# A change to a kernel

A Trainium2 kernel in raw Bass. Each change is traced through the code before it is run; then its result is given, and at the end why.

## The inputs

From the reference program:

~~~python
kernel_name = 'mk_adaln_ffn_d1_seqx_r4_2280d0'
~~~

The reference program's inputs, by name, type and shape:

~~~text
x: float32 [64, 64, 512]
cond_2048: float32 [64, 512]
L0_cond_coupling: float32 [512, 512]
L0_cond_bias: float32 [512]
L0_ffn_gate_w: float32 [8, 512]
L0_ffn_gate_bias: float32 [8]
L0_ffn_shared_gw: float32 [1408, 512]
L0_ffn_shared_dw: float32 [512, 704]
L0_ffn_up_w: float32 [8, 704, 512]
L0_ffn_down_w: float32 [8, 512, 352]
~~~

## The kernel

This version passes the check below. Parts that the changes do not touch are left out, as marked.

~~~python
from contextlib import ExitStack
import numpy as np
import concourse.bass as bass
from concourse import mybir
F32 = mybir.dt.float32
F16 = mybir.dt.float16
I32 = mybir.dt.int32
ACT = mybir.ActivationFunctionType
ALU = mybir.AluOpType
AXIS = mybir.AxisListType
P = 128
B, T, N = 64, 64, 512
NC = N // P
E = 8
H = 352
TOKENS = B * T
TILES = TOKENS // P
STEPS = P // B
STAGES = 4
GS = STEPS * STAGES
UP = NC * 2 * H
HK = [(k, min(P, H - k)) for k in range(0, H, P)]
WC = UP + len(HK) * N
DT, EPS, ALPHA, BETA, CLAMP = 0.01, 0.08, 0.7, 0.8, 20.0
STEP = [DT / 2, DT / 2, DT, DT / 6]
SW = 2.0 ** 8
SX = 2.0 ** 11
ST = 2.0 ** 15
SH = 2.0 ** 4
ROW = N + 1 + E
IOW = 16 * -(-ROW // 16)
REGION = TOKENS + P
NO_ROWS = E * REGION
TAGS = 4
SLOTS = (TOKENS * 2 + E * (P - 1)) // P + 1
GROUPS = (2,) * 16
FIRST_OF = [sum(GROUPS[:g]) for g in range(len(GROUPS) + 1)]
GM = max(GROUPS)
assert FIRST_OF[-1] == TILES
def full_tiles(tiles):
    return -(-(2 * P * tiles - E * (P - 1)) // P)
def group_of(tile):
    return sum(first <= tile for first in FIRST_OF[1:])
def listed_groups(n):
    return sum(first < n - 1 for first in FIRST_OF[1:])
PIECES = [(c, min(N, UP - c), P) for c in range(0, UP, N)] + [(UP + k * N, N, HK[k][1]) for k in range(len(HK))]
PT = 2 * len(PIECES)
FIRST = NC + 1
WTILES = (E + 2) // 2
STG = 3
PIECES_OF = (3,2,2,2,2,3,2,2)
PIECES_AT = [range(sum(PIECES_OF[:i]), sum(PIECES_OF[:i + 1])) for i in range(GS)]
BY_POOL = [n in [at[-1] for at in PIECES_AT] for n in range(PT)]
assert PT % STG == 0
SPLIT_LATE = (0, 5, 6)
ROUTE_FIRST = [((), (), (), (), ()),
               ((0,), (1,), (2,), (3,), (4,)),
               ((5,), (6,), (7,), (8,), (9,)),
# ... lines 59 to 63 left out
ROUTE_SECOND = [((), (), (), (25,), (26,)),
# ... lines 65 to 71 left out
ROUTE_LAST = [((), (), (), (), ()),
# ... lines 73 to 79 left out
NROUTE, ENTER = 44, 33
def route_of(tile):
    if tile == TILES:
        return len(GROUPS) - 1, ROUTE_LAST
    if tile in FIRST_OF[1:]:
        return group_of(tile - 1), ROUTE_FIRST
    if tile - 1 in FIRST_OF[1:]:
        return group_of(tile - 2), ROUTE_SECOND
    return None
X_AT, X0 = [], [0]
for n in range(TILES + 1):
    ready = full_tiles(FIRST_OF[listed_groups(n)])
    X_AT.append(2 if n > WTILES and ready >= X0[n] + (3 if n == TILES else 2) else 0)
    X0.append(X0[n] + X_AT[n])
XTILE = X_AT.index(2)
assert all(X_AT[XTILE:])
XFIRST = X0[TILES + 1]
JOBS0 = [0, 0]
JOB_OF = []
# ... lines 99 to 103 left out
    def __init__(self, tile, jobs=None, xjobs=None):
        self.tile = tile
        self.jobs0 = JOBS0[tile] if jobs is None else jobs
        self.x0 = X0[tile] if xjobs is None else xjobs
    def tiles(self, per, off=0, local=0):
        return per * (self.tile + off) + local
    def jobs(self, j):
        return self.jobs0 + j
    def xjobs(self, x, per=1, local=0):
        return per * (self.x0 + x) + local
ENDING = Pos(TILES)
def tail_pos(it):
    return Pos(TILES + 1, JOBS0[TILES + 1] + 2 * it, XFIRST + 2 * it)
NTAIL = (SLOTS - XFIRST) // 2
assert SLOTS % 2 == 0
def build(nc, drive, cond, rows, coupling, bias, gate, gate_bias, up, down, out, xs):
    with ExitStack() as ctx:
        def sb(name, shape, dt=F32):
            return ctx.enter_context(nc.sbuf_tensor(name, shape, dt))
        def pb(name, shape, dt=F32):
            return ctx.enter_context(nc.psum_tensor(name, shape, dt))
        w = sb("w", [P, E + 2, 2, WC], F16)
        cw = sb("cw", [P, 2, NC, N], F16)
        gw = sb("gw", [P, 2, NC, E], F16)
        gb = sb("gb", [P, E])
# ... lines 129 to 137 left out
        qp = sb("qp", [P, 2, NC, P], F16)
        hid = sb("hid", [P, H])
        ht = sb("ht", [P, 2, len(HK), P], F16)
        io = sb("io", [P, 2, GM, IOW])
        res = sb("res", [P, N])
        x_t = [sb(f"x_t{i}", [P, 2 * NC, P], F16) for i in range(2)]
        y = [sb(f"y{i}", [P, N]) for i in range(2)]
        ident = sb("ident", [P, P])
        upper = sb("upper", [P, P], F16)
        ones = sb("ones", [P, P], F16)
# ... lines 148 to 150 left out
        fresh, upto, first_at, away, here = (sb(k, [P, E]) for k in "fresh upto first_at away here".split())
        unit = sb("unit", [P, E])
        steps_of = sb("steps_of", [P, GM])
        best, which, part = (sb(k, [P, GM]) for k in "best which part".split())
# ... lines 155 to 158 left out
        cols = sb("cols", [P, 6 + TAGS])
# ... lines 160 to 174 left out
        tanh, cube = tanh_bank[:, 0], tanh_bank[:, 1]
        RANK, TOTAL, LIST = 0, GM * E, GM * E + E
        names = ("blank cond_in consts_in consts set_up zeroed bias_rdy "
                 "w_in0 w_in1 w_in2 w_in3 w_in4 w_hi w_lo w_scaled w_lo_pool "
                 "tanh_rdy th_rdy tl_rdy sq_rdy rk_mm cubic_rdy base_rdy next_raw q_rdy "
                 "v_rdy w_rdy p_rdy p0_rdy half_base ref_rdy ref2_rdy z_rdy third_rdy drv_in0 drv_in1 d_rdy "
                 "qsum psum1 psum3 psum3a psum4 qh_rdy qp_rdy "
                 "up_mm sg_rdy h_rdy ht_mm hth_rdy hts_rdy y_mm lg_mm sc_rdy route "
                 "chosen_rdy rank_mm idx_rdy list_rdy list_mm todo_rdy "
                 "rows_rdy tags_rdy sending sent10 sent11 sent20 sent21 stored res_in res_rdy "
                 "x_t_in0 x_t_in1 tag_in0 tag_in1 tag_in2 tag_in3 y_rdy y_free fill_rdy fill_in filled_up").split()
        s = {n: ctx.enter_context(nc.semaphore(n)) for n in names}
        stage_buf = [x_t[0][:].rearrange("p a c -> p (a c)").bitcast(F32), y[0][:],
                     x_t[1][:].rearrange("p a c -> p (a c)").bitcast(F32)]
        def all_sent(eng, groups):
            for odd in range(2):
                tiles = sum(GROUPS[odd:groups:2])
                if tiles:
                    eng.wait_ge(s[f"sent1{odd}"], 16 * tiles)
                    eng.wait_ge(s[f"sent2{odd}"], 16 * tiles)
        def p_ready(eng, pos, i):
            k, st = i % STAGES, i // STAGES
            if k == 0:
                eng.wait_ge(s["p0_rdy"], pos.tiles(STEPS, 0, st + 1))
            else:
                eng.wait_ge(s["p_rdy"], pos.tiles(3 * STEPS, 0, 3 * st + k))
        def piece(pos, n):
            which, (c, cols, pp) = n // len(PIECES), PIECES[n % len(PIECES)]
            e = which + (2 * (pos.tile - 1) if pos.tile else E)
            h0 = HK[(c - UP) // N][0] if c >= UP else 0
            src = up[e, :, c:c + cols] if c < UP else down[e, h0:h0 + pp, :]
            return src, pp, cols, w[0:pp, e, 0, c:c + cols], w[0:pp, e, 1, c:c + cols]
        def split_wait(eng, pos, n):
            if n < 0 and pos.tile == 0:
                eng.wait_ge(s["w_lo"], STG + n + 1)
                return
            off, n = (0, n) if n >= 0 else (-1, n + PT)
            upto = sum(BY_POOL[m] == BY_POOL[n] for m in range(n + 1))
            if BY_POOL[n]:
                eng.wait_ge(s["w_lo_pool"], pos.tiles(sum(BY_POOL), off, upto))
            else:
                eng.wait_ge(s["w_lo"], pos.tiles(PT - sum(BY_POOL), off, FIRST + upto))
        def all_split(eng, tiles):
            eng.wait_ge(s["w_lo"], FIRST + tiles * (PT - sum(BY_POOL)) if tiles else NC)
            if tiles:
                eng.wait_ge(s["w_lo_pool"], tiles * sum(BY_POOL))
        def piece_load(eng, pos, n):
            src, pp, cols, _, _ = piece(pos, n)
            b = n % STG
            split_wait(eng, pos, n - STG)
            eng.dma_start(stage_buf[b][0:pp, 0:cols], src).then_inc(s[f"w_in{b}"], 16)
        def piece_hi(eng, pos, n):
            _, pp, cols, hi, _ = piece(pos, n)
            b = n % STG
            eng.wait_ge(s[f"w_in{b}"], pos.tiles(PT // STG * 16, 0, 16 * (n // STG + 2)))
            eng.activation(hi, stage_buf[b][0:pp, 0:cols], ACT.Copy, scale=SW).then_inc(s["w_hi"], 1)
            if BY_POOL[n]:
                eng.activation(stage_buf[b][0:pp, 0:cols], stage_buf[b][0:pp, 0:cols], ACT.Copy,
                               scale=SW).then_inc(s["w_scaled"], 1)
        def piece_lo(eng, pos, n):
            _, pp, cols, hi, lo = piece(pos, n)
            b = n % STG
            if BY_POOL[n]:
                eng.wait_ge(s["w_scaled"], pos.tiles(sum(BY_POOL), 0, sum(BY_POOL[:n + 1])))
                eng.tensor_tensor(lo, stage_buf[b][0:pp, 0:cols], hi, ALU.subtract).then_inc(s["w_lo_pool"], 1)
                return
            eng.wait_ge(s["w_hi"], pos.tiles(PT, 0, FIRST + n + 1))
            eng.scalar_tensor_tensor(lo, stage_buf[b][0:pp, 0:cols], SW, hi, ALU.mult,
                                     ALU.subtract).then_inc(s["w_lo"], 1)
        first_buf = stage_buf + [qp[:].rearrange("p a b c -> p (a b c)").bitcast(F32), hid[:]]
        first_pieces = [(coupling[:, k, :], N, cw[:, 0, k, :], cw[:, 1, k, :]) for k in range(NC)]
        first_pieces.append((gate, NC * E, gw[:, 0].rearrange("p a b -> p (a b)"), gw[:, 1].rearrange("p a b -> p (a b)")))
        block = ctx.enter_context(nc.Block())
        @block.sync
        def _(sp):
            sp.dma_start(q[0][:], cond).then_inc(s["cond_in"], 16)
            for n, (src, cols, _, _) in enumerate(first_pieces):
                sp.dma_start(first_buf[n][:, 0:cols], src).then_inc(s[f"w_in{n}"], 16)
            sp.dma_start(bias_sb[:], bias).then_inc(s["consts_in"], 16)
            sp.dma_start(gb[:], gate_bias.rearrange("(a n) -> a n", a=1).to_broadcast([P, E])).then_inc(s["consts_in"], 16)
            for t in range(STEPS):
                sp.dma_start(drv[t][:], drive[t]).then_inc(s[f"drv_in{t}"], 16)
            sp.wait_ge(s["zeroed"], 1)
            sp.dma_start(out[TOKENS:TOKENS + P, :], res[:]).then_inc(s["blank"], 16)
            sp.wait_ge(s["set_up"], 1)
            sp.dma_start(xs[NO_ROWS:NO_ROWS + P, :], io[:, 0, 0, 0:ROW]).then_inc(s["stored"], 16)
            def drive_in(pos, st):
                t = pos.tiles(STEPS, 0, st + STEPS)
                sp.wait_ge(s["qsum"], pos.tiles(3 * STEPS, 0, 3 * st + 2))
                sp.dma_start(drv[st][:], drive[t]).then_inc(s[f"drv_in{st}"], 16)
            def expert_rows_in(pos, x, row):
                slot = pos.xjobs(x)
                if slot >= 2:
                    sp.wait_ge(s["up_mm"], JOB_OF[slot - 2] + 1)
                sp.dma_start_transpose(x_t[slot % 2][:], xs[bass.ds(row, P), 0:N].bitcast(F16)).then_inc(
                    s[f"x_t_in{slot % 2}"], 16)
# ... lines 271 to 279 left out
            def rows_of_state(pos):
                g = group_of(pos.tile - 1)
                j = pos.tile - 1 - FIRST_OF[g]
                sp.wait_ge(s["qp_rdy"], pos.tiles(STEPS))
                if g >= 2 and j == 0:
                    sp.wait_ge(s[f"sent1{g % 2}"], 16 * sum(GROUPS[g % 2:g:2]))
                    sp.wait_ge(s[f"sent2{g % 2}"], 16 * sum(GROUPS[g % 2:g:2]))
                sp.dma_start_transpose(io[:, g % 2, j, 0:N].bitcast(F16).rearrange("p (c n) -> p c n", n=P),
                                       qp[:].rearrange("p a k t -> p (a k t)")).then_inc(s["rows_rdy"], 16)
# ... lines 289 to 294 left out
            def rows_of(pos, x0, x1):
                return listed(pos, x0, x1, 0, NO_ROWS)
            def experts_of(pos, x0, x1):
                return listed(pos, x0, x1, SLOTS, E - 1)
            def residual_in(pos):
                r0 = pos.tiles(P, -1)
                sp.wait_ge(s["stored"], pos.tiles(16))
                sp.dma_start(res[:], rows[r0:r0 + P, :]).then_inc(s["res_in"], 16)
            def result_out(pos):
                r0 = pos.tiles(P, -1)
                sp.wait_ge(s["res_rdy"], pos.tiles(1))
                sp.dma_start(out[r0:r0 + P, :], res[:]).then_inc(s["stored"], 16)
            def tile_part(pos, chain, weights, ffn, experts, last=False):
                if ffn:
                    rows_of_state(pos)
                if experts:
                    listed_now = listed_groups(pos.tile)
                    sp.wait_ge(s["todo_rdy"], listed_now)
                    row = rows_of(pos, 0, 3 if last else 2)
                    all_sent(sp, listed_now)
                    expert_rows_in(pos, 0, row[0])
                    e = experts_of(pos, 0, 3 if last else 2)
                for i in range(GS):
                    if weights:
                        for n in PIECES_AT[i]:
                            piece_load(sp, pos, n)
                    if ffn and i == 1:
                        residual_in(pos)
                    if chain and i == 3:
                        drive_in(pos, 0)
                    if experts and i == 3:
                        expert_rows_in(pos, 1, row[1])
                        expert_tags_in(pos, 0, row[0], e[0])
                    if ffn and i == 6:
                        result_out(pos)
                    if chain and i == 7:
                        drive_in(pos, 1)
                    if experts and i == 7:
                        expert_tags_in(pos, 1, row[1], e[1])
                    if last and i == 6:
                        all_sent(sp, len(GROUPS))
                        sp.dma_start(io[:, 0, 0, 0:ROW], xs[NO_ROWS:NO_ROWS + P, :]).then_inc(s["fill_in"], 16)
                    if last and i == 7:
                        expert_rows_in(pos, 2, row[2])
                return (row[2], e[2]) if last else None
            for n in range(TILES):
                if n == 1:
                    sp.wait_ge(s["blank"], 16)
                if n == XTILE:
                    all_split(sp, WTILES)
                tile_part(Pos(n), n < TILES - 1, n < WTILES, n > 0, X_AT[n] > 0)
            third_job = tile_part(ENDING, False, False, True, True, True)
            sp.wait_ge(s["todo_rdy"], len(GROUPS))
            pos = tail_pos(0)
            expert_rows_in(pos, 1, rows_of(pos, 1, 2)[1])
            expert_tags_in(pos, 0, *third_job)
            sp.wait_ge(s["filled_up"], 16 * E)
            sp.wait_ge(s["todo_rdy"], len(GROUPS) + 1)
            for it in range(1, NTAIL):
                pos = tail_pos(it)
# ... lines 355 to 364 left out
        def _(pool):
# ... lines 366 to 393 left out
            def stage(pos, i):
                k, st = i % STAGES, i // STAGES
                g, t = pos.tiles(GS, 0, i), pos.tiles(STEPS, 0, st)
                pool.wait_ge(s["q_rdy"], g + 1)
                if k == 0:
                    pool.wait_ge(s["d_rdy"], t + 1)
                    tt(ref[:], q[0][:], drv[st][:], ALU.add).then_inc(s["ref_rdy"], 1)
                p_ready(pool, pos, i)
                tt(vel[:], q[k][:], p[k][:], ALU.subtract).then_inc(s["v_rdy"], 1)
                if k == 2:
                    pool.wait_ge(s["psum1"], t + 1)
                    pool.wait_ge(s["base_rdy"], g + 1)
                if k == 3:
                    tt(p[1][:], p[1][:], p[3][:], ALU.add).then_inc(s["psum3a"], 1)
                    pool.wait_ge(s["psum3a"], t + 1)
                    tt(p[1][:], p[1][:], p[0][:], ALU.subtract).then_inc(s["psum3"], 1)
                else:
                    pool.wait_ge(s["w_rdy"], g + 1)
                    tt(p[k + 1][:], p[0][:], vel[:], ALU.add).then_inc(s["p_rdy"], 1)
                if k == 1:
                    pool.wait_ge(s["half_base"], g + 1)
                    pool.wait_ge(s["ref_rdy"], t + 1)
                    tt(ref[:], ref[:], drv[st][:], ALU.add).then_inc(s["ref2_rdy"], 1)
                    tt(drv[st][:], drv[st][:], q[0][:], ALU.subtract).then_inc(s["z_rdy"], 1)
# ... lines 418 to 426 left out
            def fill_up(experts):
                for e in experts:
                    pool.indirect_dma_start(
                        out=xs[:, :], out_offset=bass.IndirectOffsetOnAxis(ap=fill_idx[:, e:e + 1], axis=0),
                        in_=io[:, 0, 0, 0:ROW], in_offset=None).then_inc(s["filled_up"], 16)
            def add_result(pos, x):
                if pos.x0 + x > 0:
                    pool.wait_ge(s["y_free"], pos.xjobs(x, 16, 0))
                pool.wait_ge(s["y_rdy"], pos.xjobs(x, 1, 1))
                pool.sem_inc(s["sending"], 1)
                pool.indirect_dma_start(
                    out=out[:, :], out_offset=bass.IndirectOffsetOnAxis(ap=tok[pos.xjobs(x) % TAGS][:, 0:1], axis=0),
                    in_=y[pos.xjobs(x) % 2][:], in_offset=None, compute_op=ALU.add).then_inc(s["y_free"], 16)
            def tile_part(pos, chain, weights, before):
                for i in range(GS):
                    if chain:
                        stage(pos, i)
                    if weights:
                        for n in [n for n in PIECES_AT[i] if BY_POOL[n]]:
                            piece_lo(pool, pos, n)
                    if before and i == 0:
                        pool.wait_ge(s["stored"], pos.tiles(16))
                        add_result(pos, -2)
                    if before and i == 2:
                        add_result(pos, -1)
                    if chain and pos.tile - 1 in FIRST_OF[1:] and i in (2, 4):
                        send_rows(group_of(pos.tile - 2), i // 2 - 1)
                    if not chain and i in (5, 6):
                        send_rows(len(GROUPS) - 1, i - 5)
                    if not chain and i == 7:
                        pool.wait_ge(s["fill_in"], 16)
                        pool.wait_ge(s["fill_rdy"], 1)
                        fill_up(range(E // 2))
            for n in range(TILES + 1):
                tile_part(Pos(n), n < TILES, n < WTILES, n > 0 and X_AT[n - 1] > 0)
            pos = tail_pos(0)
            pool.wait_ge(s["stored"], 16 * (TILES + 1))
            add_result(pos, -2)
            fill_up(range(E // 2, E))
# ... lines 466 to 472 left out
        def _(act):
            def tanh_of(pos, i):
                g = pos.tiles(GS, 0, i)
                src = q[i % STAGES]
                act.wait_ge(s["q_rdy"], g + 1)
                act.activation(tanh, src[:], ACT.Tanh).then_inc(s["tanh_rdy"], 1)
                act.wait_ge(s["tanh_rdy"], g + 1)
                act.activation(th[:, 0], tanh, ACT.Copy, scale=ST).then_inc(s["th_rdy"], 1)
                act.activation(cube, src[:], ACT.Square, scale=3.0 ** -0.5).then_inc(s["sq_rdy"], 1)
            def velocity(pos, i):
                g, k = pos.tiles(GS, 0, i), i % STAGES
                act.wait_ge(s["v_rdy"], g + 1)
                act.activation(vel[:], vel[:], ACT.Copy, scale=STEP[k] * EPS * BETA).then_inc(s["w_rdy"], 1)
            def third(pos, st):
                act.wait_ge(s["z_rdy"], pos.tiles(STEPS, 0, st + 1))
                act.activation(drv[st][:], drv[st][:], ACT.Copy, scale=1.0 / 3.0).then_inc(s["third_rdy"], 1)
# ... lines 489 to 492 left out
            def gate_of(pos, j):
                act.wait_ge(s["up_mm"], pos.jobs(j) + 1)
                act.activation(hid[:], ps_g[:, 0:H], ACT.Silu, scale=1.0 / (SW * SX)).then_inc(s["sg_rdy"], 1)
            def hidden_lead(pos, j):
                act.wait_ge(s["ht_mm"], pos.jobs(j) + 1)
                act.activation(ht[:, 0], ps_t[:], ACT.Copy).then_inc(s["hth_rdy"], 1)
            def scores(pos):
                g = group_of(pos.tile - 1)
                m = GROUPS[g] * E
                act.wait_ge(s["lg_mm"], pos.tiles(1))
                act.activation(r["z"][:, 0:m], ps_l[:, 0:m], ACT.Copy, scale=1.0 / (SW * SX))
                act.activation(r["zt"][:, 0:m], ps_l[:, 0:m], ACT.Silu, scale=1.0 / (SW * SX))
                act.activation(r["sc"][:, 0:m], ps_l[:, 0:m], ACT.Tanh, scale=0.5 / (SW * SX)).then_inc(s["sc_rdy"], 1)
            def weighted(pos, x, j):
                act.wait_ge(s["y_mm"], pos.jobs(j) + 1)
                slot = pos.xjobs(x)
                act.wait_ge(s[f"tag_in{slot % TAGS}"], 32 * (slot // TAGS + 1))
                if slot >= 2:
                    act.wait_ge(s["y_free"], 16 * (slot - 1))
                act.activation(y[slot % 2][:], ps_y[:], ACT.Identity, scale=ws[slot % TAGS]).then_inc(s["y_rdy"], 1)
            def tile_part(pos, chain, weights, ffn, experts, before):
                for i in range(GS):
                    if chain and i % STAGES:
                        velocity(pos, i)
                    if before and i == 0:
                        hidden_lead(pos, -1)
                    if ffn and i in (1, 3):
                        gate_of(pos, i // 2)
                    if experts and i in (5, 7):
                        gate_of(pos, i // 2)
                    if ffn and i in (2, 4):
                        hidden_lead(pos, i // 2 - 1)
                    if experts and i == 6:
                        hidden_lead(pos, 2)
                    if chain and i % STAGES == 0:
                        velocity(pos, i)
                    if weights:
                        for n in PIECES_AT[i]:
                            piece_hi(act, pos, n)
                    if chain:
                        tanh_of(pos, i + 1)
                        if i % STAGES == 1:
                            third(pos, i // STAGES)
                        if i % STAGES == STAGES - 1:
                            st = i // STAGES
                            if ffn and st == 0:
                                act.wait_ge(s["rows_rdy"], pos.tiles(16))
                            act.activation(qp[:, 0, :, st * B:(st + 1) * B], q[0][:], ACT.Copy,
                                           scale=SX).then_inc(s["qh_rdy"], 1)
                    if pos.tile in FIRST_OF[1:] and i == 0:
                        scores(pos)
                    if before and i == 1:
                        weighted(pos, -1, -1)
                    if experts and i == 7:
                        weighted(pos, 0, 2)
# ... lines 548 to 552 left out
            for n in range(TILES + 1):
                if n == 1:
                    act.wait_ge(s["stored"], 16)
                tile_part(Pos(n), n < TILES, n < WTILES, n > 0, X_AT[n] > 0, n > 0 and X_AT[n - 1] > 0)
            pos = tail_pos(0)
            hidden_lead(pos, -1)
            for it in range(NTAIL):
# ... lines 560 to 562 left out
        def _(dve):
# ... lines 564 to 576 left out
            def next_tile(pos):
                return Pos(pos.tile + 1)
            def drive_of(pos, st):
                dve.wait_ge(s[f"drv_in{st}"], pos.tiles(16, 0, 16))
                stt(drv[st][:], drv[st][:], DT / 2, bias_sb[:].rearrange("p (c o) -> p c o", o=1).to_broadcast([P, NC, B]),
                    ALU.mult, ALU.add).then_inc(s["d_rdy"], 1)
# ... lines 583 to 641 left out
            def tanh_rest(pos, i):
                dve.wait_ge(s["sq_rdy"], pos.tiles(GS, 0, i + 2))
                stt(th[:, 1], tanh, ST, th[:, 0], ALU.mult, ALU.subtract).then_inc(s["tl_rdy"], 1)
            def state_rest(pos, st, off=0):
                cols = slice(st * B, (st + 1) * B)
                dve.wait_ge(s["qh_rdy"], pos.tiles(STEPS, off, st + 1))
                stt(qp[:, 1, :, cols], q[0][:], SX, qp[:, 0, :, cols], ALU.mult, ALU.subtract).then_inc(s["qp_rdy"], 1)
# ... lines 649 to 657 left out
                def by_tile(t):
                    return t.rearrange("p (a e) -> p a e", e=E)
                def of_token(t):
                    return t[:, 0:m].rearrange("p (a o) -> p a o", o=1).to_broadcast([P, m, E])
                def of_expert(t):
                    return t[:].rearrange("p (o e) -> p o e", o=1).to_broadcast([P, m, E])
# ... lines 664 to 759 left out
            def list_out(nth):
                dve.wait_ge(s["list_mm"], nth)
                dve.tensor_copy(todo[:], ps_n[0:1, LIST:LIST + 2 * SLOTS]).then_inc(s["todo_rdy"], 1)
            def hidden(pos, j):
                dve.wait_ge(s["sg_rdy"], pos.jobs(j) + 1)
                stt(hid[:], ps_u[:, 0:H], SH / (SW * SX), hid[:], ALU.mult, ALU.mult).then_inc(s["h_rdy"], 1)
            def hidden_rest(pos, j):
                dve.wait_ge(s["hth_rdy"], pos.jobs(j) + 1)
                tt(ht[:, 1], ps_t[:], ht[:, 0], ALU.subtract).then_inc(s["hts_rdy"], 1)
            def shared_out(pos):
                dve.wait_ge(s["y_mm"], pos.jobs(1) + 1)
                dve.wait_ge(s["res_in"], pos.tiles(16))
                stt(res[:], ps_y[:], 1.0 / (SW * SH), res[:], ALU.mult, ALU.add).then_inc(s["res_rdy"], 1)
            def tile_part(pos, chain, weights, ffn, experts, before, more):
                g, table = route_of(pos.tile) or (0, ROUTE_LAST)
                routed = route_of(pos.tile) is not None
                for i in range(GS):
                    if chain:
                        base_of(pos, i, ffn)
                    else:
                        if i == 0:
                            end_of_tile(pos)
                        for at in table[i][:2]:
                            routing(g, at)
                    if chain and i == STAGES:
                        state_rest(pos, 0)
                    if ffn and i == 3 or experts and i == 7:
                        hidden(pos, i // 2)
                    if routed:
                        routing(g, table[i][2])
                    if weights:
                        for n in [n for n in PIECES_AT[i] if not BY_POOL[n]][:-1 if i in SPLIT_LATE else None]:
                            piece_lo(dve, pos, n)
                    if ffn and i == 6:
                        shared_out(pos)
                    if chain:
                        next_state(pos, i)
                    if routed:
                        routing(g, table[i][3])
                    if chain:
                        sums(pos, i)
                        if i == 0:
                            drive_of(pos, 1)
                        if i == STAGES and more:
                            drive_of(next_tile(pos), 0)
                    if ffn and i == 1 or experts and i == 5:
                        hidden(pos, i // 2)
                    if weights and i in SPLIT_LATE:
                        piece_lo(dve, pos, [n for n in PIECES_AT[i] if not BY_POOL[n]][-1])
                    if before and i == 0:
                        hidden_rest(pos, -1)
                    if ffn and i in (2, 4):
                        hidden_rest(pos, i // 2 - 1)
                    if experts and i == 6:
                        hidden_rest(pos, 2)
                    if chain:
                        tanh_rest(pos, i)
                    if routed:
                        routing(g, table[i][4])
                    if not chain and i == 5:
                        dve.tensor_scalar(fill_idx[:], count[:], slots_of, None, ALU.add).then_inc(s["fill_rdy"], 1)
# ... lines 821 to 829 left out
            for n in range(TILES + 1):
                if n == 1:
                    dve.wait_ge(s["stored"], 16)
                tile_part(Pos(n), n < TILES, n < WTILES, n > 0, X_AT[n] > 0,
                          n > 0 and X_AT[n - 1] > 0, n < TILES - 1)
            list_out(len(GROUPS))
            pos = tail_pos(0)
            hidden_rest(pos, -1)
            dve.wait_ge(s["todo_rdy"], len(GROUPS))
            dve.tensor_scalar(fresh[:], rem[:], 0.5, None, ALU.is_ge).then_inc(s["route"], 1)
            routing(len(GROUPS), range(ENTER, NROUTE), ENTER - 1)
            tail_part(pos, True)
# ... lines 842 to 844 left out
        def _(pe):
# ... lines 846 to 859 left out
            PAIRS = ((0, 0), (0, 1), (1, 0))
# ... lines 861 to 875 left out
            def turn_of(pos, j):
                pe.wait_ge(s["h_rdy"], pos.jobs(j) + 1)
                for k, (h0, hn) in enumerate(HK):
                    last = pe.transpose(ps_t[0:hn, k], hid[:, h0:h0 + hn], ident[:])
                last.then_inc(s["ht_mm"], 1)
            def down_of(pos, j, weights, first=True, final=True):
                pe.wait_ge(s["hts_rdy"], pos.jobs(j) + 1)
                for k, (_, hn) in enumerate(HK):
                    for a, b in PAIRS:
                        last = mm(ps_y[:], ht[0:hn, a, k], weights(hn, b, UP + k * N, N),
                                  start=first and k == 0 and a == b, stop=final and k == len(HK) - 1 and a == 1)
                last.then_inc(s["y_mm"], 1)
            def shared(a):
                return lambda pp, b, c, n: w[0:pp, E + a, b, c:c + n]
            def expert(e):
                return lambda pp, b, c, n: w[0:pp, bass.ds(e, 1), b, c:c + n].rearrange("p o c -> p (o c)")
            def expert_up(pos, x, j, e):
                slot = pos.xjobs(x)
                pe.wait_ge(s[f"x_t_in{slot % 2}"], 16 * (slot // 2 + 1))
                up_of(pos, j, x_t[slot % 2][:].rearrange("p (a b) c -> p a b c", a=2), expert(e))
            def ranks(g):
                m = GROUPS[g]
                pe.wait_ge(s["tags_rdy"], g + 1)
                for back in range(m):
                    mm(ps_n[:, RANK + back * E:RANK + m * E], (ones if back else upper)[:], chosen[:, 0:(m - back) * E],
# ... lines 901 to 910 left out
            def experts_of(pos, x0, x1=2):
                at, n = pos.xjobs(x0, 1, SLOTS), x1 - x0
                _, found = nc.values_load_multi_w_load_instructions(
                    todo[0:1, at:at + n],
                    engines=[mybir.EngineType.PE], min_val=0, max_val=E - 1)
                return dict(zip(range(x0, x1), found))
            def tile_part(pos, chain, ffn, experts, before, last=False):
                for i in range(GS):
                    if chain:
                        chain_of(pos, i)
                    if ffn and i == 0:
                        if listed_groups(pos.tile):
                            pe.wait_ge(s["todo_rdy"], listed_groups(pos.tile))
                        router(pos)
                        up_of(pos, 0, qp, shared(0))
                        if experts:
                            e = experts_of(pos, -1 if before else 0, 3 if last else 2)
                    if ffn and i == 1:
                        if before:
                            pe.wait_ge(s["y_rdy"], pos.xjobs(-1))
                            down_of(pos, -1, expert(e[-1]))
                        turn_of(pos, 0)
                    if ffn and i == 2:
                        up_of(pos, 1, qp, shared(1))
                    if ffn and i == 3:
                        if before:
                            pe.wait_ge(s["y_rdy"], pos.xjobs(0))
                        down_of(pos, 0, shared(0), final=False)
                        turn_of(pos, 1)
                    if last and i == 3:
                        ranks(group_of(pos.tile - 1))
                    if experts and i == 4:
                        expert_up(pos, 0, 2, e[0])
                    if ffn and i == 5:
                        down_of(pos, 1, shared(1), first=False)
                    if experts and i == 5:
                        turn_of(pos, 2)
                    if experts and i == 6:
                        expert_up(pos, 1, 3, e[1])
                    if experts and i == 7:
                        pe.wait_ge(s["res_rdy"], pos.tiles(1))
                        down_of(pos, 2, expert(e[0]))
                        turn_of(pos, 3)
                    if chain and i == 6 and pos.tile - 1 in FIRST_OF[1:]:
                        list_row(group_of(pos.tile - 2) + 1)
                    if chain and i == 7 and pos.tile in FIRST_OF[1:]:
                        ranks(group_of(pos.tile - 1))
                    if last and i == 7:
                        list_row(group_of(pos.tile - 1) + 1)
                return e if last else None
            def tail_part(pos, e):
                for x in range(2):
                    expert_up(pos, x, x, e[x])
                    pe.wait_ge(s["y_rdy"], pos.xjobs(x - 1))
                    down_of(pos, x - 1, expert(e[x - 1]))
                    turn_of(pos, x)
            pe.wait_ge(s["set_up"], 1)
            for n in range(TILES):
                if n in (0, 1, XTILE):
                    all_split(pe, min(n, WTILES))
                tile_part(Pos(n), True, n > 0, X_AT[n] > 0, n > 0 and X_AT[n - 1] > 0)
            e = tile_part(ENDING, False, True, True, True, True)
            pos = tail_pos(0)
            e = {x - 2: number for x, number in e.items()}
            expert_up(pos, 0, 0, e[0])
            pe.wait_ge(s["todo_rdy"], len(GROUPS))
            e.update(experts_of(pos, 1))
            pe.wait_ge(s["y_rdy"], pos.xjobs(-1))
            down_of(pos, -1, expert(e[-1]))
            turn_of(pos, 0)
# ... lines 981 to 993 left out
def kernel(x, cond_2048, L0_cond_coupling, L0_cond_bias, L0_ffn_gate_w, L0_ffn_gate_bias, L0_ffn_shared_gw,
# ... lines 995 to 997 left out
    def split(a, n):
        return np.ascontiguousarray(a.reshape(n, P, -1).transpose(1, 0, 2))
# ... lines 1000 to 1005 left out
        half = slice(i * H, (i + 1) * H)
# ... lines 1007 to 1020 left out
    aps = [nc.dram_tensor(n, a.shape, F32, kind="ExternalInput").ap() for n, a in arrays.items()]
    out = nc.dram_tensor("result", (TOKENS + P, N), F32, kind="ExternalOutput").ap()
    xs = nc.dram_tensor("expert_rows", (NO_ROWS + P, ROW), F32, kind="Internal").ap()
# ... lines 1024 to 1027 left out
~~~

## The check

Each version is built for the chip and then run in the instruction-level simulator with its race detector on. The run must end, and the outputs must be finite and agree with the reference within bounds. A version can fail by a data race, a semaphore race, a deadlock, NaN or inf, wrong values, a read of memory that it has not written, or a refusal by the build. The simulator fills memory that was never written with NaN and refuses most reads of bytes that still belong to an earlier tile.

## Change 1, to the kernel above

~~~diff
--- before.py
+++ after.py
@@ -43,16 +43,25 @@
     return sum(first <= tile for first in FIRST_OF[1:])
 def listed_groups(n):
     return sum(first < n - 1 for first in FIRST_OF[1:])
-PIECES = [(c, min(N, UP - c), P) for c in range(0, UP, N)] + [(UP + k * N, N, HK[k][1]) for k in range(len(HK))]
-PT = 2 * len(PIECES)
 FIRST = NC + 1
-WTILES = (E + 2) // 2
-STG = 3
-PIECES_OF = (3,2,2,2,2,3,2,2)
-PIECES_AT = [range(sum(PIECES_OF[:i]), sum(PIECES_OF[:i + 1])) for i in range(GS)]
-BY_POOL = [n in [at[-1] for at in PIECES_AT] for n in range(PT)]
-assert PT % STG == 0
-SPLIT_LATE = (0, 5, 6)
+PIECES = [(2 * H, P)] * NC + [(N, hn) for _, hn in HK]
+PIECE_AT = [2 * sum(cols for cols, _ in PIECES[:n]) for n in range(len(PIECES))]
+W16 = 2 * WC
+AHEAD = 3 * 2 * N
+PER = len(PIECES)
+NP = (E + 2) * PER
+BY_POOL = [n % PER >= (NC if n < 2 * PER else PER // 2) for n in range(NP)]
+HI_AT = {}
+for n in range(NP):
+    g = (2, 2, 3, 3, 4, 4, 4, 5, 5, 5, 6, 6, 6, 7, 7, 7)[n] if n < 16 else GS + n - 16
+    HI_AT.setdefault(g, []).append(n)
+LO_AT = {g + (g >= GS): at for g, at in HI_AT.items()}
+LOAD_AT = {}
+for e in range(E):
+    g = max(1, PER * e - 3)
+    LOAD_AT[g] = (e, True)
+    LOAD_AT[g + 2] = (e, False)
+XFIRST_TILE = max(LO_AT) // GS + 1
 ROUTE_FIRST = [((), (), (), (), ()),
                ((0,), (1,), (2,), (3,), (4,)),
                ((5,), (6,), (7,), (8,), (9,)),
@@ -89,7 +98,7 @@
 X_AT, X0 = [], [0]
 for n in range(TILES + 1):
     ready = full_tiles(FIRST_OF[listed_groups(n)])
-    X_AT.append(2 if n > WTILES and ready >= X0[n] + (3 if n == TILES else 2) else 0)
+    X_AT.append(2 if n >= XFIRST_TILE and ready >= X0[n] + (3 if n == TILES else 2) else 0)
     X0.append(X0[n] + X_AT[n])
 XTILE = X_AT.index(2)
 assert all(X_AT[XTILE:])
@@ -122,7 +131,9 @@
             return ctx.enter_context(nc.sbuf_tensor(name, shape, dt))
         def pb(name, shape, dt=F32):
             return ctx.enter_context(nc.psum_tensor(name, shape, dt))
-        w = sb("w", [P, E + 2, 2, WC], F16)
+        arena = sb("arena", [P, (E + 2) * W16 + AHEAD], F16)
+        w = arena[:, 0:(E + 2) * W16].rearrange("p (e c) -> p e c", c=W16)
+        late = [arena[:, (E + 2) * W16 + i * 2 * N:(E + 2) * W16 + (i + 1) * 2 * N] for i in range(3)]
         cw = sb("cw", [P, 2, NC, N], F16)
         gw = sb("gw", [P, 2, NC, E], F16)
         gb = sb("gb", [P, E])
@@ -140,8 +151,8 @@
         ht = sb("ht", [P, 2, len(HK), P], F16)
         io = sb("io", [P, 2, GM, IOW])
         res = sb("res", [P, N])
-        x_t = [sb(f"x_t{i}", [P, 2 * NC, P], F16) for i in range(2)]
-        y = [sb(f"y{i}", [P, N]) for i in range(2)]
+        x_t = [late[i].rearrange("p (c t) -> p c t", t=P) for i in range(2)]
+        y = [late[2].bitcast(F32), sb("y1", [P, N])]
         ident = sb("ident", [P, P])
         upper = sb("upper", [P, P], F16)
         ones = sb("ones", [P, P], F16)
@@ -175,6 +186,8 @@
         tanh, cube = tanh_bank[:, 0], tanh_bank[:, 1]
         RANK, TOTAL, LIST = 0, GM * E, GM * E + E
         names = ("blank cond_in consts_in consts set_up zeroed bias_rdy "
+                 "w_up0 w_up1 w_up2 w_up3 w_up4 w_up5 w_up6 w_up7 w_up8 w_up9 "
+                 "w_down0 w_down1 w_down2 w_down3 w_down4 w_down5 w_down6 w_down7 w_down8 w_down9 "
                  "w_in0 w_in1 w_in2 w_in3 w_in4 w_hi w_lo w_scaled w_lo_pool "
                  "tanh_rdy th_rdy tl_rdy sq_rdy rk_mm cubic_rdy base_rdy next_raw q_rdy "
                  "v_rdy w_rdy p_rdy p0_rdy half_base ref_rdy ref2_rdy z_rdy third_rdy drv_in0 drv_in1 d_rdy "
@@ -184,8 +197,7 @@
                  "rows_rdy tags_rdy sending sent10 sent11 sent20 sent21 stored res_in res_rdy "
                  "x_t_in0 x_t_in1 tag_in0 tag_in1 tag_in2 tag_in3 y_rdy y_free fill_rdy fill_in filled_up").split()
         s = {n: ctx.enter_context(nc.semaphore(n)) for n in names}
-        stage_buf = [x_t[0][:].rearrange("p a c -> p (a c)").bitcast(F32), y[0][:],
-                     x_t[1][:].rearrange("p a c -> p (a c)").bitcast(F32)]
+        first_buf = [half.bitcast(F32) for half in late]
         def all_sent(eng, groups):
             for odd in range(2):
                 tiles = sum(GROUPS[odd:groups:2])
@@ -198,50 +210,46 @@
                 eng.wait_ge(s["p0_rdy"], pos.tiles(STEPS, 0, st + 1))
             else:
                 eng.wait_ge(s["p_rdy"], pos.tiles(3 * STEPS, 0, 3 * st + k))
-        def piece(pos, n):
-            which, (c, cols, pp) = n // len(PIECES), PIECES[n % len(PIECES)]
-            e = which + (2 * (pos.tile - 1) if pos.tile else E)
-            h0 = HK[(c - UP) // N][0] if c >= UP else 0
-            src = up[e, :, c:c + cols] if c < UP else down[e, h0:h0 + pp, :]
-            return src, pp, cols, w[0:pp, e, 0, c:c + cols], w[0:pp, e, 1, c:c + cols]
-        def split_wait(eng, pos, n):
-            if n < 0 and pos.tile == 0:
-                eng.wait_ge(s["w_lo"], STG + n + 1)
+        def piece(n):
+            e, k = divmod(n, PER)
+            cols, pp = PIECES[k]
+            at = e * W16 + PIECE_AT[k]
+            raw = arena[0:pp, at + AHEAD:at + AHEAD + 2 * cols].bitcast(F32)
+            return raw, arena[0:pp, at:at + cols], arena[0:pp, at + cols:at + 2 * cols]
+        def up_load(eng, e):
+            at = e * W16 + AHEAD
+            eng.dma_start(arena[:, at:at + 2 * UP].bitcast(F32), up[e - 2 if e >= 2 else E + e]).then_inc(s[f"w_up{e}"], 16)
+        def down_load(eng, e):
+            if e == E + 1:
+                eng.wait_ge(s["w_lo"], FIRST)
+            for k, (h0, hn) in enumerate(HK):
+                eng.dma_start(piece(e * PER + NC + k)[0], down[e - 2 if e >= 2 else E + e, h0:h0 + hn, :]).then_inc(
+                    s[f"w_down{e}"], 16)
+        def split_until(eng, n):
+            eng.wait_ge(s["w_lo"], FIRST + n - sum(BY_POOL[:n]))
+            if sum(BY_POOL[:n]):
+                eng.wait_ge(s["w_lo_pool"], sum(BY_POOL[:n]))
+        def piece_hi(eng, n):
+            raw, hi, _ = piece(n)
+            e, k = divmod(n, PER)
+            if k == 0:
+                eng.wait_ge(s[f"w_up{e}"], 16)
+            if k == NC:
+                eng.wait_ge(s[f"w_down{e}"], 16 * len(HK))
+            split_until(eng, max(n - 1, 0))
+            eng.activation(hi, raw, ACT.Copy, scale=SW).then_inc(s["w_hi"], 1)
+        def piece_scaled(eng, n):
+            raw, _, _ = piece(n)
+            eng.activation(raw, raw, ACT.Copy, scale=SW).then_inc(s["w_scaled"], 1)
+        def piece_lo(eng, n):
+            raw, hi, lo = piece(n)
+            if BY_POOL[n]:
+                eng.wait_ge(s["w_scaled"], sum(BY_POOL[:n + 1]))
+                eng.tensor_tensor(lo, raw, hi, ALU.subtract).then_inc(s["w_lo_pool"], 1)
                 return
-            off, n = (0, n) if n >= 0 else (-1, n + PT)
-            upto = sum(BY_POOL[m] == BY_POOL[n] for m in range(n + 1))
-            if BY_POOL[n]:
-                eng.wait_ge(s["w_lo_pool"], pos.tiles(sum(BY_POOL), off, upto))
-            else:
-                eng.wait_ge(s["w_lo"], pos.tiles(PT - sum(BY_POOL), off, FIRST + upto))
-        def all_split(eng, tiles):
-            eng.wait_ge(s["w_lo"], FIRST + tiles * (PT - sum(BY_POOL)) if tiles else NC)
-            if tiles:
-                eng.wait_ge(s["w_lo_pool"], tiles * sum(BY_POOL))
-        def piece_load(eng, pos, n):
-            src, pp, cols, _, _ = piece(pos, n)
-            b = n % STG
-            split_wait(eng, pos, n - STG)
-            eng.dma_start(stage_buf[b][0:pp, 0:cols], src).then_inc(s[f"w_in{b}"], 16)
-        def piece_hi(eng, pos, n):
-            _, pp, cols, hi, _ = piece(pos, n)
-            b = n % STG
-            eng.wait_ge(s[f"w_in{b}"], pos.tiles(PT // STG * 16, 0, 16 * (n // STG + 2)))
-            eng.activation(hi, stage_buf[b][0:pp, 0:cols], ACT.Copy, scale=SW).then_inc(s["w_hi"], 1)
-            if BY_POOL[n]:
-                eng.activation(stage_buf[b][0:pp, 0:cols], stage_buf[b][0:pp, 0:cols], ACT.Copy,
-                               scale=SW).then_inc(s["w_scaled"], 1)
-        def piece_lo(eng, pos, n):
-            _, pp, cols, hi, lo = piece(pos, n)
-            b = n % STG
-            if BY_POOL[n]:
-                eng.wait_ge(s["w_scaled"], pos.tiles(sum(BY_POOL), 0, sum(BY_POOL[:n + 1])))
-                eng.tensor_tensor(lo, stage_buf[b][0:pp, 0:cols], hi, ALU.subtract).then_inc(s["w_lo_pool"], 1)
-                return
-            eng.wait_ge(s["w_hi"], pos.tiles(PT, 0, FIRST + n + 1))
-            eng.scalar_tensor_tensor(lo, stage_buf[b][0:pp, 0:cols], SW, hi, ALU.mult,
-                                     ALU.subtract).then_inc(s["w_lo"], 1)
-        first_buf = stage_buf + [qp[:].rearrange("p a b c -> p (a b c)").bitcast(F32), hid[:]]
+            eng.wait_ge(s["w_hi"], FIRST + n + 1)
+            eng.scalar_tensor_tensor(lo, raw, SW, hi, ALU.mult, ALU.subtract).then_inc(s["w_lo"], 1)
+        first_buf = first_buf + [qp[:].rearrange("p a b c -> p (a b c)").bitcast(F32), hid[:]]
         first_pieces = [(coupling[:, k, :], N, cw[:, 0, k, :], cw[:, 1, k, :]) for k in range(NC)]
         first_pieces.append((gate, NC * E, gw[:, 0].rearrange("p a b -> p (a b)"), gw[:, 1].rearrange("p a b -> p (a b)")))
         block = ctx.enter_context(nc.Block())
@@ -254,6 +262,9 @@
             sp.dma_start(gb[:], gate_bias.rearrange("(a n) -> a n", a=1).to_broadcast([P, E])).then_inc(s["consts_in"], 16)
             for t in range(STEPS):
                 sp.dma_start(drv[t][:], drive[t]).then_inc(s[f"drv_in{t}"], 16)
+            for e in range(2):
+                up_load(sp, e)
+                down_load(sp, e)
             sp.wait_ge(s["zeroed"], 1)
             sp.dma_start(out[TOKENS:TOKENS + P, :], res[:]).then_inc(s["blank"], 16)
             sp.wait_ge(s["set_up"], 1)
@@ -304,7 +315,7 @@
                 r0 = pos.tiles(P, -1)
                 sp.wait_ge(s["res_rdy"], pos.tiles(1))
                 sp.dma_start(out[r0:r0 + P, :], res[:]).then_inc(s["stored"], 16)
-            def tile_part(pos, chain, weights, ffn, experts, last=False):
+            def tile_part(pos, chain, ffn, experts, last=False):
                 if ffn:
                     rows_of_state(pos)
                 if experts:
@@ -315,9 +326,9 @@
                     expert_rows_in(pos, 0, row[0])
                     e = experts_of(pos, 0, 3 if last else 2)
                 for i in range(GS):
-                    if weights:
-                        for n in PIECES_AT[i]:
-                            piece_load(sp, pos, n)
+                    if pos.tiles(GS, 0, i) in LOAD_AT:
+                        e, is_up = LOAD_AT[pos.tiles(GS, 0, i)]
+                        (up_load if is_up else down_load)(sp, e + 2)
                     if ffn and i == 1:
                         residual_in(pos)
                     if chain and i == 3:
@@ -341,9 +352,9 @@
                 if n == 1:
                     sp.wait_ge(s["blank"], 16)
                 if n == XTILE:
-                    all_split(sp, WTILES)
-                tile_part(Pos(n), n < TILES - 1, n < WTILES, n > 0, X_AT[n] > 0)
-            third_job = tile_part(ENDING, False, False, True, True, True)
+                    split_until(sp, NP)
+                tile_part(Pos(n), n < TILES - 1, n > 0, X_AT[n] > 0)
+            third_job = tile_part(ENDING, False, True, True, True)
             sp.wait_ge(s["todo_rdy"], len(GROUPS))
             pos = tail_pos(0)
             expert_rows_in(pos, 1, rows_of(pos, 1, 2)[1])
@@ -437,13 +448,13 @@
                 pool.indirect_dma_start(
                     out=out[:, :], out_offset=bass.IndirectOffsetOnAxis(ap=tok[pos.xjobs(x) % TAGS][:, 0:1], axis=0),
                     in_=y[pos.xjobs(x) % 2][:], in_offset=None, compute_op=ALU.add).then_inc(s["y_free"], 16)
-            def tile_part(pos, chain, weights, before):
+            def tile_part(pos, chain, before):
                 for i in range(GS):
                     if chain:
                         stage(pos, i)
-                    if weights:
-                        for n in [n for n in PIECES_AT[i] if BY_POOL[n]]:
-                            piece_lo(pool, pos, n)
+                    for n in LO_AT.get(pos.tiles(GS, 0, i), ()):
+                        if BY_POOL[n]:
+                            piece_lo(pool, n)
                     if before and i == 0:
                         pool.wait_ge(s["stored"], pos.tiles(16))
                         add_result(pos, -2)
@@ -458,7 +469,7 @@
                         pool.wait_ge(s["fill_rdy"], 1)
                         fill_up(range(E // 2))
             for n in range(TILES + 1):
-                tile_part(Pos(n), n < TILES, n < WTILES, n > 0 and X_AT[n - 1] > 0)
+                tile_part(Pos(n), n < TILES, n > 0 and X_AT[n - 1] > 0)
             pos = tail_pos(0)
             pool.wait_ge(s["stored"], 16 * (TILES + 1))
             add_result(pos, -2)
@@ -510,7 +521,7 @@
                 if slot >= 2:
                     act.wait_ge(s["y_free"], 16 * (slot - 1))
                 act.activation(y[slot % 2][:], ps_y[:], ACT.Identity, scale=ws[slot % TAGS]).then_inc(s["y_rdy"], 1)
-            def tile_part(pos, chain, weights, ffn, experts, before):
+            def tile_part(pos, chain, ffn, experts, before):
                 for i in range(GS):
                     if chain and i % STAGES:
                         velocity(pos, i)
@@ -526,11 +537,15 @@
                         hidden_lead(pos, 2)
                     if chain and i % STAGES == 0:
                         velocity(pos, i)
-                    if weights:
-                        for n in PIECES_AT[i]:
-                            piece_hi(act, pos, n)
+                    for n in HI_AT.get(pos.tiles(GS, 0, i), ()):
+                        piece_hi(act, n)
+                        if pos.tile == 0 and BY_POOL[n]:
+                            piece_scaled(act, n)
                     if chain:
                         tanh_of(pos, i + 1)
+                        for n in HI_AT.get(pos.tiles(GS, 0, i), ()):
+                            if pos.tile > 0 and BY_POOL[n]:
+                                piece_scaled(act, n)
                         if i % STAGES == 1:
                             third(pos, i // STAGES)
                         if i % STAGES == STAGES - 1:
@@ -553,7 +568,7 @@
             for n in range(TILES + 1):
                 if n == 1:
                     act.wait_ge(s["stored"], 16)
-                tile_part(Pos(n), n < TILES, n < WTILES, n > 0, X_AT[n] > 0, n > 0 and X_AT[n - 1] > 0)
+                tile_part(Pos(n), n < TILES, n > 0, X_AT[n] > 0, n > 0 and X_AT[n - 1] > 0)
             pos = tail_pos(0)
             hidden_lead(pos, -1)
             for it in range(NTAIL):
@@ -770,7 +785,7 @@
                 dve.wait_ge(s["y_mm"], pos.jobs(1) + 1)
                 dve.wait_ge(s["res_in"], pos.tiles(16))
                 stt(res[:], ps_y[:], 1.0 / (SW * SH), res[:], ALU.mult, ALU.add).then_inc(s["res_rdy"], 1)
-            def tile_part(pos, chain, weights, ffn, experts, before, more):
+            def tile_part(pos, chain, ffn, experts, before, more):
                 g, table = route_of(pos.tile) or (0, ROUTE_LAST)
                 routed = route_of(pos.tile) is not None
                 for i in range(GS):
@@ -787,9 +802,10 @@
                         hidden(pos, i // 2)
                     if routed:
                         routing(g, table[i][2])
-                    if weights:
-                        for n in [n for n in PIECES_AT[i] if not BY_POOL[n]][:-1 if i in SPLIT_LATE else None]:
-                            piece_lo(dve, pos, n)
+                    if pos.tile == 0:
+                        for n in LO_AT.get(i, ()):
+                            if not BY_POOL[n]:
+                                piece_lo(dve, n)
                     if ffn and i == 6:
                         shared_out(pos)
                     if chain:
@@ -804,8 +820,10 @@
                             drive_of(next_tile(pos), 0)
                     if ffn and i == 1 or experts and i == 5:
                         hidden(pos, i // 2)
-                    if weights and i in SPLIT_LATE:
-                        piece_lo(dve, pos, [n for n in PIECES_AT[i] if not BY_POOL[n]][-1])
+                    if pos.tile > 0:
+                        for n in LO_AT.get(pos.tiles(GS, 0, i), ()):
+                            if not BY_POOL[n]:
+                                piece_lo(dve, n)
                     if before and i == 0:
                         hidden_rest(pos, -1)
                     if ffn and i in (2, 4):
@@ -830,7 +848,7 @@
             for n in range(TILES + 1):
                 if n == 1:
                     dve.wait_ge(s["stored"], 16)
-                tile_part(Pos(n), n < TILES, n < WTILES, n > 0, X_AT[n] > 0,
+                tile_part(Pos(n), n < TILES, n > 0, X_AT[n] > 0,
                           n > 0 and X_AT[n - 1] > 0, n < TILES - 1)
             list_out(len(GROUPS))
             pos = tail_pos(0)
@@ -885,10 +903,15 @@
                         last = mm(ps_y[:], ht[0:hn, a, k], weights(hn, b, UP + k * N, N),
                                   start=first and k == 0 and a == b, stop=final and k == len(HK) - 1 and a == 1)
                 last.then_inc(s["y_mm"], 1)
+            def w_at(b, c):
+                if c < UP:
+                    k, at = divmod(c, 2 * H)
+                    return PIECE_AT[k] + b * 2 * H + at
+                return PIECE_AT[NC + (c - UP) // N] + b * N
             def shared(a):
-                return lambda pp, b, c, n: w[0:pp, E + a, b, c:c + n]
+                return lambda pp, b, c, n: w[0:pp, a, w_at(b, c):w_at(b, c) + n]
             def expert(e):
-                return lambda pp, b, c, n: w[0:pp, bass.ds(e, 1), b, c:c + n].rearrange("p o c -> p (o c)")
+                return lambda pp, b, c, n: w[0:pp, 2:][0:pp, bass.ds(e, 1), w_at(b, c):w_at(b, c) + n].rearrange("p o c -> p (o c)")
             def expert_up(pos, x, j, e):
                 slot = pos.xjobs(x)
                 pe.wait_ge(s[f"x_t_in{slot % 2}"], 16 * (slot // 2 + 1))
@@ -966,8 +989,12 @@
                     turn_of(pos, x)
             pe.wait_ge(s["set_up"], 1)
             for n in range(TILES):
-                if n in (0, 1, XTILE):
-                    all_split(pe, min(n, WTILES))
+                if n == 0:
+                    pe.wait_ge(s["w_lo"], NC)
+                if n == 1:
+                    split_until(pe, 2 * PER)
+                if n == XTILE:
+                    split_until(pe, NP)
                 tile_part(Pos(n), True, n > 0, X_AT[n] > 0, n > 0 and X_AT[n - 1] > 0)
             e = tile_part(ENDING, False, True, True, True, True)
             pos = tail_pos(0)
~~~

### Trace

1. The diff in order.
- Constants: PIECES, PIECE_AT, W16, AHEAD, PER, NP, BY_POOL, HI_AT, LO_AT, LOAD_AT, XFIRST_TILE; WTILES, STG, PT, SPLIT_LATE go.
- `X_AT` tests `n >= XFIRST_TILE`.
- SBUF: `arena` holds `w` and `late`; `x_t` and `y[0]` are views of `late`.
- Semaphores: `w_up0..9`, `w_down0..9`.
- Helpers: `piece`, `up_load`, `down_load`, `split_until`, `piece_hi`, `piece_scaled`, `piece_lo`.
- Sync: startup loads, LOAD_AT, wait at XTILE.
- Pool, Activation, DVE: LO_AT and HI_AT loops, changed arguments.
- PE: `w_at`, `shared`, `expert`, waits at tiles 0, 1, XTILE.

2. Geometry. UP = 4·704 = 2816, WC = 4352, W16 = 8704. PIECE_AT = 0, 1408, 2816, 4224, 5632, 6656, 7680, ending at 8704. AHEAD = 3072, PER = 7, NP = 70. `arena` is 90112 fp16 = 180224 bytes. Old: 174080 + 4096 + 4096 = 182272. New: 180224 + 2048 for `y1` = 182272. No growth. `late` starts at byte 174080 = 32·5440, and its slices step 2048 bytes, so the 32-byte alignment that the Trainium skill (DMA: Bandwidth & Descriptors) asks of a DMA transpose holds. All raw offsets are even in fp16, hence aligned for fp32.

3. Can a load land on live bytes? `up_load` e writes block e at 3072..8704; `down_load` e writes block e+1 at 0..3072. These ranges are disjoint for all e. Block e is otherwise written only by hi/lo of e and by the in-place scaling of raw pieces, and `piece_hi` waits for `w_up{e}` ≥ 16 at k = 0. Down of e-1 was awaited at its k = 4, earlier on the in-order Activation queue. `w_down` takes three DMAs and the wait is 48, the full count, as the Trainium skill requires. The exception is e = 9, whose down rows fill `late`, where `first_buf[0..2]` lives: `eng.wait_ge(s["w_lo"], FIRST)` waits for all 5 first splits. That overlap is ordered.

4. Does hi/lo of n destroy raw data still needed? Its range [at, at+2·cols) meets raw of pieces stored at at-3072 onward.
- k = 2: 2816..4224 meets raw of 0..1152, piece k0 = n-2, and the previous block's last piece, n-3.
- k = 4: raw 2560..3584, pieces k1 and k2, n-3 and n-2.
- k = 5: 3584..4608, k2 and k3, n-3 and n-2.
- k = 6: 4608..5632, k3, n-3.
- next k = 0: 5632..7040, k4 and k5, n-2 at the latest.
- next k = 1: 7040..8448, k5 and k6, n-2 at the latest.
`split_until(eng, max(n - 1, 0))` covers pieces 0..n-2 exactly. Own raw begins 3072 on, beyond 1408. `piece_lo` of n follows hi of n through `w_hi` or `w_scaled`, inheriting that order. Raw n-1 begins at least 1664 past `at`, so it is untouched.

5. Counts. The w_lo threshold for n is 5 + n - pools before n. For n = 14, six pools (k = 4, 5, 6 twice): w_lo ≥ 13, w_lo_pool ≥ 6. DVE lo of n waits `w_hi` ≥ 5+n+1, and Activation issues every hi in order. `w_scaled` counts pool pieces in order whether issued before or after `tanh_of`. Each counter has one producing engine in the printed lines.

6. Could tile 0 cycle? Stages hold 0,1 | 2,3 | 4,5,6 | 7,8,9 | 10,11,12 | 13,14,15 at g = 2..7.
- g = 4: hi 6 needs lo 4, on Pool after stage(4). Its `w_rdy` comes from velocity(4), ahead of the pieces; `d_rdy` 2 comes from DVE at i = 0. DVE has no piece there.
- g = 6: hi 12 needs lo 10 on DVE, which needs hi 10, which needs lo 8 from g = 5.
- g = 7: DVE lo 15 needs hi 15, which needs Pool lo 13 after stage(7). With k = 3 that stage needs `q_rdy` 8, `p_rdy` 6 and `w_scaled`, issued at once in tile 0. Neither follows DVE's step-7 pieces: next_state(6) precedes.
`base_of`, `next_state` and `sums` are left out, so their inner waits are not checked. No printed wait closes a loop.

7. Later tiles. hi of n is at g = n-8, lo at n-7; hi of 18 at g = 10 needs lo 16 at g = 9; hi of 69 at g = 61 needs lo 67 at g = 60. The needed lo is always one stage behind. hidden at i = 1 stands before DVE's lo and needs gate_of, which precedes Activation's pieces. Scaled 17 is issued after tanh at g = 9 and consumed at g = 10.

8. Load timing. Loads come at g = 1,3 | 4,6 | 11,13 | 18,20 | ... | 46,48. Block 2 is needed at g = 7 (n = 14) and down at n = 18, g = 10; block 3 at g = 13; block 4 at g = 20; block 9 at g = 55. Sync's earlier waits at those points are on work of the current tile or earlier. LOAD_AT overwrites the local `e`, also used for experts: would that corrupt it? The last load is g = 48, tile 6, and experts start later, so no.

9. XTILE. max LO_AT = 62, so XFIRST_TILE = 8. n = 8: three listed groups, 6 tiles, full_tiles = 5 ≥ 2. Under the old rule n = 6 and 7 gave 1, so 8 was already first. n = 9: 5 ≥ 4; n = 11: 9 ≥ 8; n = 32: 53 ≥ 48+3. The assert holds; XFIRST = 50, SLOTS = 72, NTAIL = 11 are unchanged. Lo 69 falls in tile 7, step 6, before Sync's `split_until(sp, NP)` stalls anything.

10. First use of `late` as x_t and y. Sync's transpose at tile 8 follows `split_until(sp, NP)`, hence the last raw reads. Activation's y[0] write waits for `y_mm`, behind `x_t_in`. Whether any left-out setup line borrows these views cannot be seen.

11. PE addresses. Memory block order is shared 0,1 then experts 2..9; loads use `up[E + e]` for e < 2 and `up[e - 2]` otherwise. `shared(a)` reads block a; `expert(e)` slices from 2 with e ≤ 7, block 9 at most. `w_at(1, 1056)` = 1408 + 704 + 352, within piece 1's lo; down k = 2 maps to 7680 + 512b. `up_of` is left out; 352-wide reads at multiples of 352 never straddle a 704 piece, and one PSUM bank holds 512 fp32, so 704-wide reads would not fit. The 96-row piece is read only in `0:hn`.

12. Build matters. Semaphores rise from 81 to 101, under the 256 on the core, of which some are reserved. The calls of the four changed `tile_part` functions match their argument lists. fp32 raw and fp16 hi/lo are the old operand types, all SBUF. In-place scaling still follows the hi read on the Activation queue, as in the old kernel, which passes the check.

13. Weighing. The riskiest new access is hi/lo of n overwriting raw of n-2, closed by `split_until(eng, max(n - 1, 0))`, with `w_lo` ≥ FIRST guarding the last down load. No fault found; residual doubt lies in left-out lines. The forecast is a pass.

Verdict before the run: it passes the check (chance of passing: 88 in 100).

### Result

The version passed the check. It also gave the right result on a Trainium2 chip.

## Why change 1 passed

A near version deadlocked:

~~~text
DeadlockException: Deadlock detected!
simulate(): machine quiescent with 53 timeline(s) still parked — deadlock:
  core 0 I-16704: parked on SemWait { wait: SyncWait { sync_type: semaphore, id: 137, ant_name: Some("th_rdy"), wait_mode: sem_ge_imm, wait_value: Some(5), wait_reg: None }, receive_overhead_ns: 29 }
  core 0 I-16721: 
~~~

From that version to this one:

~~~diff
--- before.py
+++ after.py
@@ -803,4 +803,8 @@
                     if routed:
                         routing(g, table[i][2])
+                    if pos.tile == 0:
+                        for n in LO_AT.get(i, ()):
+                            if not BY_POOL[n]:
+                                piece_lo(dve, n)
                     if ffn and i == 6:
                         shared_out(pos)
~~~

The easiest place to break is the new wait in `piece_hi`: `split_until(eng, max(n - 1, 0))`. Raw weights lie `AHEAD` = 3072 columns past their hi/lo place, so piece n overwrites raw data of pieces up to n-2. Activation must therefore wait for those splits, and that wait sits ahead of `tanh_of(pos, i + 1)`.

In tile 0, `HI_AT` gives pieces 0, 1 at g = 2 and 2, 3 at g = 3. Piece 2 waits for `w_lo` ≥ 5 + 1 = 6. The sixth increment is DVE's lo of piece 0, issued by `if pos.tile == 0: for n in LO_AT.get(i, ())` at i = 2, before `next_state`.

The near version lacks exactly those lines, and the other DVE loop runs only for `pos.tile > 0`. `w_lo` then stays at 5 and Activation stops before `tanh_of(pos, 4)`, the call at i = 3 that makes the fifth `th_rdy`. The message shows I-16704 parked on `th_rdy` ≥ 5, which fits. The waiter is likely on PE, in the left-out `chain_of`; the stalled Activation wait is not in the printed part.

The deciding rule comes from the code: each `w_lo` wait counts splits that DVE must issue before the work waiting behind Activation. The message fits it, and the repair by those lines alone bears it out.

The trace in hindsight. The forecast was right. Steps 4 to 7 decided it: the overlap reaches only n-2, the thresholds match the splits, and each needed split is issued before the engines wait on each other. One detail of step 7 is inexact without harm: the needed lo is not always one stage behind, since hi of 17 at g = 9 needs lo 15 from g = 7, two stages behind. Step 6 worked g = 4, 6 and 7 but not g = 3, where piece 2 needs `w_lo` ≥ 6, the first place the near version stops. Step 6 rested in part on the left-out `base_of`, `next_state` and `sums`, step 10 on left-out setup lines, and step 11 on `up_of`; the pass settles these doubts for the simulator, and the chip run gave the right result.

To carry over. When weights are split in place over their own raw data, list for each hi write the lo splits that its wait counts, and find in every tile, the first included, the line that issues each one before anything that depends on what the waiting engine issues behind that wait.
